# A change to a kernel

A Trainium2 kernel in raw Bass for eight cores. Each change is traced through the code before it is run; then its result is given, and at the end why.

## The inputs

From the reference program:

~~~python
kernel_name = 'mk_macaron_d1_jaxref_1024_1448ea'
def setup_inputs(seed: int = 0):
    np.random.seed(seed)
    _w = jnp.asarray
    def _L0_attn_setup():
        import jax, jax.numpy as jnp
        import numpy as np
        DIM = 1024
        DIM_HEAD = 128
        HEADS = 8
        DIM_INNER = DIM_HEAD * HEADS
        key = jax.random.key(seed)
        k_x, k_qkv, k_out = jax.random.split(key, 3)
        x = jax.random.normal(k_x, (2, 2048, DIM), dtype=jnp.float32)
        gamma = jnp.ones((DIM,), dtype=jnp.float32)
        w_qkv = jax.random.uniform(k_qkv, (DIM_INNER * 3, DIM), dtype=jnp.float32, minval=-1.0, maxval=1.0) / np.sqrt(DIM)
        w_out = jax.random.uniform(k_out, (DIM, DIM_INNER), dtype=jnp.float32, minval=-1.0, maxval=1.0) / np.sqrt(DIM_INNER)
        return {'x': x, 'gamma': gamma, 'w_qkv': w_qkv, 'w_out': w_out}
    _L0_attn_in = _L0_attn_setup()
    def _L0_ffn_setup():
        import jax, jax.numpy as jnp
        import numpy as np
        LORA_DIM = 16
        LORA_TOKEN_INDEX = 1
        B, S, D, H = (4, 2048, 1024, 4096)
        key = jax.random.key(seed)
        ks = jax.random.split(key, 6)
        x = jax.random.normal(ks[0], (B, S, D), dtype=jnp.float32)
        W1 = jax.random.normal(ks[1], (H, D), dtype=jnp.float32) * 0.02
        b1 = jnp.zeros((H,), dtype=jnp.float32)
        W2 = jax.random.normal(ks[2], (D, H), dtype=jnp.float32) * 0.02
        b2 = jnp.zeros((D,), dtype=jnp.float32)
        scale = jnp.asarray(0.001, dtype=jnp.float32)
        return {'x': x, 'W1': W1, 'b1': b1, 'W2': W2, 'b2': b2, 'scale': scale}
    _L0_ffn_in = _L0_ffn_setup()
    _d = {
        "L0_attn_x": _L0_attn_in["x"],
        "L0_attn_gamma": _L0_attn_in["gamma"],
        "L0_attn_w_qkv": _L0_attn_in["w_qkv"],
        "L0_attn_w_out": _L0_attn_in["w_out"],
        "L0_ffn_W1": _L0_ffn_in["W1"],
        "L0_ffn_b1": _L0_ffn_in["b1"],
        "L0_ffn_W2": _L0_ffn_in["W2"],
        "L0_ffn_b2": _L0_ffn_in["b2"],
        "L0_ffn_scale": _L0_ffn_in["scale"],
    }
    _x0 = _d["L0_attn_x"]
    _d["L0_attn_x"] = jax.random.normal(jax.random.fold_in(jax.random.key(seed), 1), (16, 2048, 1024), dtype=_x0.dtype)
    del _x0
    return _d
~~~

## The kernel

This version passes the check below. Parts that the changes do not touch are left out, as marked.

~~~python
import contextlib
import numpy as np
import ml_dtypes
import concourse.bass as bass
import concourse.mybir as mybir
F32 = mybir.dt.float32
BF16 = mybir.dt.bfloat16
AF = mybir.ActivationFunctionType
ALU = mybir.AluOpType
AX = mybir.AxisListType
bfnp = ml_dtypes.bfloat16
DM = 1024
S = 2048
BPC = 2
H = 4096
CC = 8
HC = 32
DH = 128
HEADS = 8
# ... lines 20 to 48 left out
        self.sem, self.step, self.known = sem, step, known
# ... lines 50 to 54 left out
    def at(self, key):
        return self.known[key] if self.known is not None else 1
COMPUTE_SIGS = (
    "sum_mm", "sq_mm", "tr_mm", "even_mm", "h_mm", "m_mm", "proj_mm", "nrm_mm", "s_mm", "rs_mm", "pv_mm", "op_mm",
    "sq", "musq", "lnv", "rstd", "lt_ev", "odd", "gelu", "ev", "proj_ev", "nsq", "bnd_mm", "nmask", "nln", "nsqrt", "exp", "b2h",
    "add", "var", "sub", "xnd", "nmax", "nprod", "nneg", "recip", "hi", "lo", "comb", "take", "oaev", "resa", "wbt", "zero",
    "tsum", "ssum", "rad", "rap", "addp", "xnp",
)
DMA_SIGS = ("ini", "late", "xs0", "xs1", "xs2", "fl0", "fl1", "wc0", "wc1", "wc2", "last") + tuple(
    f"xl{i}" for i in range(8)) + tuple(f"st{i}" for i in range(8)) + tuple(
    f"sp{i}" for i in range(4)) + tuple(f"rl{i}" for i in range(3))
def fresh(st, seq, ti):
    return ti == 0 and not (st == "f1" and seq > 0)
def quads(st, seq, ti, p):
    if ti == 1 and p == 0:
        return [(n, nh) for nh in range(2) for n in range(3)] + [(3, 0), (3, 1)]
    if fresh(st, seq, ti) and p == 0:
        first = [(0, 0), (1, 0), (0, 1), (1, 1)]
    else:
        first = [(0, 0), (0, 1), (1, 0), (1, 1)]
    return first + [(n, nh) for n in range(2, 4) for nh in range(2)]
def next_norms(st, seq, ti):
    if ti == 0:
        return (st, seq, NT), (st, seq, NT + 512)
    if st == "f1":
        return ("at", seq, 0), ("at", seq, 512)
    if seq + 1 < BPC:
        return ("f1", seq + 1, 0), ("f1", seq + 1, 512)
    return None
AT_SLABS = [(hh, n) for hh in range(NHALF) for n in (2, 0, 1)] + [(0, 3), (1, 3)]
FEED = [(seq, st, idx) for seq in range(BPC) for st in ("f1", "f2") for idx in range(16)]
RAW_POS = (0, 1, 2, 0, 1, 0, 2, 1)
SUM_POS = {4: 2, 5: 1, 6: 0, 7: 2}
SUMS = ("S2", "S1", "S3", "S4")
PRODUCTS = ((0, "raw", 0, 0), (1, "raw", 1, 1), (0, "sum", 0, 4), (2, "sum", 1, 3),
            (0, "sum", 2, 5), (2, "sum", 3, 2), (0, "raw", 3, 6))
OUT_OF = ((0, 0), (0, 0), (0, 1), (1, 1), (1, 1), (0, 1), (1, 0))
FINAL_POS = {(0, 0): 1, (0, 1): 5, (1, 0): 6, (1, 1): 4}
NE = 6
def slot_of(st, seq, pos):
    return (pos - seq - (st == "f2")) % 3
def dram_slab(idx):
    p, n = divmod(idx, 8)
    return 2 * n + p if n < 4 else 8 + 4 * p + n - 4
def ev_no(f, ti, p, j, pos):
    return EV_NO[f, ti, p, j, pos]
EVICTED = ((0, 2, 3, 4), (0, 2, 3, 4, 6))
ON_DVE = ((1, 5, 6), (1, 5))
BIASED = (0, 2, 4, 6)
EV_KEYS = [((st, seq), ti, p, j, pos) for seq in range(BPC) for st in ("f1", "f2") for ti in range(2)
           for p in range(2) for j in range(4) for pos in EVICTED[p]]
EV_NO = {key: n for n, key in enumerate(EV_KEYS)}
AHEAD = 3
UNITS = [(h, qb) for h in range(HEADS) for qb in range(4)]
FIRST = [("v", 0, t) for t in range(8)]
FIRST += [(kind, h, nb) for kind in "qk" for h in range(2) for nb in range(2)]
FIRST += [("q", 0, 2), ("k", 0, 2), ("q", 1, 2), ("k", 1, 2)] + [("v", 0, t) for t in range(8, 12)]
FIRST += [("q", 0, 3), ("k", 0, 3)] + [("v", 0, t) for t in range(12, 16)] + [("q", 1, 3), ("k", 1, 3)]
LATER = []
for _h in range(2, HEADS):
    LATER += [(kind, _h, nb) for kind in "qk" for nb in range(4)]
# ... lines 116 to 128 stand in the diff
        self.due = later
    def hurry(self, ui):
        self.items += [item for t, item in self.due if item[0] in ("comb", "tail") and item[3] == ui]
        self.due = [d for d in self.due if not (d[1][0] in ("comb", "tail") and d[1][3] == ui)]
    def add(self, item, time):
        self.items.append(item)
        self.now += time
        self.settle()
    def after(self, time, item):
        self.due.append((self.now + time, item))
    def half(self, kind, h, nb, half):
        self.open = half == 0
# ... lines 141 to 156 stand in the diff
        for half in range(2):
            o.half(*group, half)
    later = [group + (half,) for group in LATER for half in range(2)]
    ops = [("op", 0, oc, half) for oc in range(OPS) for half in range(2)]
    scored, g = [], 0
    for ui, (h, qb) in enumerate(UNITS):
        nkt = qb * 4 + 4
        todo = [(ui, kt) for kt in range(len([1 for u, _, _ in scored if u == ui]), nkt)]
        if ui + 1 < len(UNITS):
            todo += [(ui + 1, kt) for kt in range(AHEAD)]
        put = 0
        for kt in range(nkt):
            while todo and len(scored) <= AHEAD:
                u, k = todo.pop(0)
                o.add(("s",) + UNITS[u] + (k, g, u), 0.2)
                scored.append((u, k, g))
                g += 1
            u, k, gi = scored.pop(0)
            assert (u, k) == (ui, kt)
            o.add(("pv", h, qb, kt, gi, ui), 0.25)
            if kt == 1:
                o.hurry(ui - 1)
            if kt % 8 == 7 or kt == nkt - 1:
                o.add(("sum", h, qb, kt // 8, gi, ui), 0.25 * (kt % 8 + 1) / 4)
            while put < (HALVES[h][qb] * (kt + 1) + nkt - 1) // nkt:
                o.half(*(ops if h == HEADS - 1 else later).pop(0))
                put += 1
        if qb > 0:
            o.items.append(("split", h, qb, ui))
            o.after(2.0, ("comb", h, qb, ui))
            o.after(2.0, ("tail", h, qb, ui))
        else:
            o.items.append(("tail", h, qb, ui))
# ... lines 190 to 195 stand in the diff
AT_MEAN = {5: 1024, 9: 1536}
AT_MUSQ = {5: 1024, 9: 1536}
AT_RSTD = {6: 1024, 13: 1536}
SCHED = attn_order()
S_BANK = (0, 1, 2)
SUM_OF = {i[4]: (i[5], i[3] // 8) for i in SCHED if i[0] == "pv"}
RING = 12
LAST_G = {i[5]: i[4] for i in SCHED if i[0] == "pv"}
LAST_PROJ = [i[1:4] for i in SCHED if i[0] == "proj"][-1]
def emit(tables):
    nc = bass.Bass("TRN2", target_bir_lowering=False, dynamic_dma_scratch_size=8192)
    C = host_constants()
    xT = nc.dram_tensor("xT", [BPC, CC, 128, S], F32, kind="ExternalInput").ap()
    outT = nc.dram_tensor("outT", [BPC, CC, 128, S], F32, kind="ExternalOutput").ap()
    wall = nc.dram_tensor("wall", [NSLAB, 128, SLABW], F32, kind="ExternalInput").ap()
    smallh = nc.dram_tensor("smallh", [128, SM_W], F32, kind="ExternalInput").ap()
    kept = nc.dram_tensor("kept", [2 * BPC, 16, 128, SLABW], BF16).ap()
    consts = {k: nc.inline_tensor(v, name=k).ap() for k, v in C.items()}
    with contextlib.ExitStack() as ctx:
        def sb(name, shape, dtype):
            return ctx.enter_context(nc.sbuf_tensor(name, shape, dtype))
        R = sb("R", [128, CC * S], F32)
        arena = sb("arena", [128, HC * NT], BF16)
        xn = sb("xn", [128, CC * S], BF16)
        wb = [sb(f"wb{i}", [128, SLABW], BF16) for i in range(3)]
        tA = sb("tA", [128, 512], F32)
        tB = sb("tB", [128, 512], F32)
        rstd = sb("rstd", [128, 512], F32)
        tC = sb("tC", [128, 512], F32)
        sqt = sb("sqt", [128, 1024], BF16)
        pb = sb("pb", [128, 512 * RING], BF16)
        lt = sb("lt", [128, DM], BF16)
        oddc = [sb(f"oddc{i}", [128, 64], F32) for i in range(2)]
        small = sb("small", [128, SM_W], F32)
        b2half = sb("b2half", [128, CC], F32)
        ident = sb("ident", [128, 128], BF16)
        meanb = sb("meanb", [128, 128], BF16)
        onesb = sb("onesb", [128, 128], BF16)
        meanf = sb("meanf", [128, 128], F32)
        partb = sb("partb", [128, 128], BF16)
        tri = sb("tri", [128, 128], BF16)
        cols = sb("cols", [128, 6], F32)
        nrm = sb("nrm", [128, 2], F32)
        nrd = sb("nrd", [128, 8], F32)
        nrx = sb("nrx", [128, 4], F32)
        negm = sb("negm", [128, HEADS], F32)
        b1c = small[:, SM_B1:SM_B1 + HC]
        gamc = small[:, SM_GAM:SM_GAM + CC]
        scol = small[:, SM_SCALE:SM_SCALE + 1]
        F = [xn[:, 8192 + 4096 * i: 12288 + 4096 * i].bitcast(F32) for i in range(2)]
        nsq = [t[:, 256 * i: 256 * (i + 1)].bitcast(BF16) for t in (tC, rstd) for i in range(2)]
        hi, lo = sqt[:, 0:512], sqt[:, 512:1024]
# ... lines 248 to 258 left out
        def xsl(st, cc, n0, w=512):
# ... lines 260 to 273 left out
        def r_ready(e, st, seq, n0, cc):
            if st == "f1" and seq == 0:
                name = ("xs0", "xs1", "xs2", "xs2")[n0 // 512]
                e.wait_ge(g[name].sem, g[name].at(7 if name == "xs2" else 3))
            elif st == "f1":
                for c in range(CC):
                    e.wait_ge(g[f"xl{c}"].sem, g[f"xl{c}"].at((seq, n0 // NT)))
            elif st == "at":
                added(e, seq, "f1", cc, n0)
# ... lines 283 to 289 left out
        def qcol(h, nb):
            return (QO0 + h * S if h < 5 else V0 + (h - 5) * S) + nb * 512
# ... lines 292 to 295 left out
        def ln_places(st, n0):
            if (st, n0) == ("at", 1536):
                return tB, tA, rstd, 6, 4
            if (st, n0) in (("f1", 0), ("f1", NT), ("at", 0), ("f2", 512), ("f2", NT)):
# ... lines 300 to 307 left out
        def summed_on_dve(st, seq, n0):
            return (st, seq) == ("f1", 0) and n0 < NT or st == "at" and n0 >= NT
        def odd_at(st, seq):
            return oddc[(2 * seq + (st == "f2")) % 2]
        def released(st, seq, ti, p, n):
            f = (st, seq)
            before = (f, ti, p - 1) if p else (f, ti - 1, 1) if ti else (("f2", seq - 1), 1, 1) if st == "f1" else None
# ... lines 315 to 334 left out
        def stored(e, feed, n_over):
            seq, st, idx = feed
            e.wait_ge(g[f"sp{n_over % 4}"].sem, g[f"sp{n_over % 4}"].at((seq, st, n_over)))
        def attn_slab(e, seq, hh, n):
            m = AT_SLABS.index((hh, n))
# ... lines 340 to 342 left out
        def tensor_program(pe):
# ... lines 344 to 348 left out
            def ln_mean(st, seq, n0):
                k = (st, seq, n0)
                src, _, _, b, _ = ln_places(st, n0)
# ... lines 352 to 357 left out
            def ln_square(st, seq, n0, cc):
# ... lines 359 to 362 left out
                pe.wait_ge(g["sq"].sem, g["sq"].at((k, cc)))
# ... lines 364 to 374 left out
            def even_row(feed, half):
                seq, st, idx = feed
                p, n = divmod(idx, 8)
# ... lines 378 to 385 left out
                freed[4] = ("wbt", (feed, half if n >= 4 else 1))
            def weights(st, seq, ti, p, n, half):
                if ti == 0:
                    pe.wait_ge(g["wbt"].sem, g["wbt"].at(((seq, st, 8 * p + n), half)))
# ... lines 390 to 392 left out
            def side(st, seq, ti, p, slot):
# ... lines 394 to 413 left out
                if a[0] == "f1" and a[2] == 0:
                    if slot == 46:
                        turn_tokens("f1", a[1])
                    if slot == 49:
                        even_row((a[1], "f1", 0), 0)
# ... lines 419 to 463 left out
            def start():
                for cc in range(CC):
                    ln_square("f1", 0, 0, cc)
                ln_mean("f1", 0, 0)
                for cc in range(CC):
                    ln_square("f1", 0, 512, cc)
                turn_tokens("f1", 0)
                even_row((0, "f1", 0), 0)
                ln_mean("f1", 0, 512)
            def attn(seq):
                wo = {}
                def out_projection(qb, oc, b, f0, f1):
# ... lines 476 to 479 left out
                    for f8 in range(f0, f1):
# ... lines 481 to 484 left out
                    if f1 == 2 * HPH:
                        m.then_inc(g["op_mm"].sem, g["op_mm"].up((seq, qb, oc)))
                        freed[b] = ("resa", (seq, oc, qb * 512))
                pe.wait_ge(g["late"].sem, g["late"].at("all"))
                turn, scoring, groups = 0, False, 0
                for item in SCHED:
                    what = item[0]
                    if what in ("proj", "op", "norm", "bound"):
                        rot = (6, 7) if scoring else (0, 1, 2)
                        b = rot[turn % len(rot)]
                    if what == "proj":
                        _, kind, h, nb, half = item
                        if half == 0:
# ... lines 498 to 505 left out
                            wt = attn_slab(pe, seq, h // (1 if kind == "v" else 4), "qkv".index(kind))
                            pe.wait_ge(g["xnd"].sem,
                                       g["xnd"].at(("at", seq, (nb // 4 if kind == "v" else nb) * 512, CC - 1)))
                        for cc in range(4 * half, 4 * half + 4):
                            if kind == "v":
                                m = pe.matmul(ps[b][:, :], xsl("at", cc, nb * 128, 128),
                                              wt[:, cc * 512:(cc + 1) * 512], start=(cc == 0), stop=(cc == CC - 1))
                            else:
                                c0 = cc * 512 + (h % 4) * 128
                                m = pe.matmul(ps[b][:, :], wt[:, c0:c0 + 128], xsl("at", cc, nb * 512),
                                              start=(cc == 0), stop=(cc == CC - 1))
                        if half == 1:
                            m.then_inc(g["proj_mm"].sem, g["proj_mm"].up((seq, kind, h, nb)))
                            freed[b] = ("proj_ev", (seq, kind, h, nb))
                            turn += 1
                    elif what == "op":
                        _, _, qb, oc, half = item
# ... lines 523 to 526 left out
                    elif what == "norm":
                        _, kind, h = item
# ... lines 529 to 535 left out
                    elif what == "bound":
                        h = item[1]
# ... lines 538 to 543 left out
                    elif what == "s":
                        _, h, qb, kt, gi, ui = item
# ... lines 546 to 563 left out
                    elif what == "pv":
                        _, h, qb, kt, gi, ui = item
# ... lines 566 to 575 left out
                    elif what == "sum":
                        _, h, qb, batch, gi, ui = item
# ... lines 578 to 592 left out
                    elif what == "comb":
                        _, h, qb, ui = item
# ... lines 595 to 621 left out
            for seq in range(BPC):
                if seq == 0:
                    start()
                ffn("f1", seq)
                attn(seq)
                ffn("f2", seq)
        def scalar_program(act):
            held = {}
            def free(name):
                for s, k in held.get(name, ()):
                    act.wait_ge(g[s].sem, g[s].at(k))
            def ln_square(st, seq, n0, cc):
# ... lines 634 to 637 left out
                act.activation(sqt[:, pr * 512:(pr + 1) * 512], rsl(cc, n0), AF.Square).then_inc(
                    g["sq"].sem, g["sq"].up((k, cc)))
                held[f"sqt{pr}"] = [("sq_mm", (k, cc))]
            def ln_musq(st, seq, n0):
                k = (st, seq, n0)
                _, mus, _, b, _ = ln_places(st, n0)
# ... lines 644 to 647 left out
            def ln_rstd(st, seq, n0):
                k = (st, seq, n0)
                _, mus, dev, _, _ = ln_places(st, n0)
# ... lines 651 to 658 left out
                if (st, n0) != ("at", NT):
                    held["tA"] = last
                    held["rstd"] = last
# ... lines 662 to 664 left out
            def tokens(st, seq):
# ... lines 666 to 674 left out
                held["lt"] = [("even_mm", (last, 1))]
                held[f"odd{(2 * seq + (st == 'f2')) % 2}"] = [("wbt", (last, 1))]
# ... lines 677 to 684 left out
            def ffn(st, seq):
                f = (st, seq)
                for ti in range(2):
                    for p in range(2):
# ... lines 689 to 701 left out
                        for j in range(4):
                            for pos, (bank, _, _, _) in enumerate(PRODUCTS):
# ... lines 704 to 719 left out
            def side(st, seq, ti, p, slot):
# ... lines 721 to 736 left out
                if a[0] == "f1" and a[2] == 0 and slot == 47:
                    tokens("f1", a[1])
            def attn(seq):
                turn, scoring, groups = 0, False, 0
                for item in SCHED:
                    what = item[0]
                    if what == "s" and not scoring:
                        scoring, turn = True, 0
                        for name, pos in (("rad", 5), ("rap", 6)):
                            act.wait_ge(g[name].sem, g[name].at((("f1", seq), 1, 1, 3, pos)))
                    if what == "norm" or what == "bound" or (what == "op" and item[4] == 1):
                        turn += 1
                    if what == "proj" and item[4] == 1:
                        _, kind, h, nb, half = item
# ... lines 751 to 753 left out
                        act.wait_ge(g["proj_mm"].sem, g["proj_mm"].at((seq, kind, h, nb)))
                        if kind == "q":
                            if h >= 5 and nb == 0:
                                act.wait_ge(g["pv_mm"].sem, g["pv_mm"].at((seq, LAST_G[15])))
                            i = act.mul(arena[:, qcol(h, nb):qcol(h, nb) + 512], ps[b][:, :], float(SCALE_ATTN))
                        elif kind == "k":
                            if h >= 3 and nb == 0:
                                act.wait_ge(g["pv_mm"].sem, g["pv_mm"].at((seq, LAST_G[4 * (h - 3) + 3])))
                            i = act.copy(arena[:, kcol(h, nb * 512):kcol(h, nb * 512) + 512], ps[b][:, :])
                        else:
                            i = act.copy(arena[:, vcol(h, nb):vcol(h, nb) + 512], ps[b][:, :])
                        i.then_inc(g["proj_ev"].sem, g["proj_ev"].up((seq, kind, h, nb)))
# ... lines 766 to 774 left out
                    elif what == "root":
                        h = item[1]
# ... lines 777 to 782 left out
                    elif what == "s":
                        _, h, qb, kt, gi, ui = item
# ... lines 785 to 793 left out
                held["rstd"] = [("nrm_mm", (seq, "k", HEADS - 1))]
                held["sqt0"] = held["sqt1"] = [("comb", (seq, 31))]
                front("f2", seq)
            act.wait_ge(g["ini"].sem, g["ini"].at("all"))
            for seq in range(BPC):
                if seq == 0:
                    front("f1", 0)
                    act.mul(b2half[:, :], small[:, SM_B2:SM_B2 + CC], 0.5).then_inc(g["b2h"].sem, g["b2h"].up(0))
                    act.wait_ge(g["b2h"].sem, g["b2h"].at(0))
                ffn("f1", seq)
                attn(seq)
                ffn("f2", seq)
        def vector_program(dve):
            held = {}
            def free(name):
                for s, k in held.get(name, ()):
                    dve.wait_ge(g[s].sem, g[s].at(k))
            def ln_add(st, seq, n0, j):
# ... lines 812 to 815 left out
                if j == 0:
                    if t is tB:
                        free("tB")
                        held["tB"] = [("sum_mm", k)]
# ... lines 820 to 829 left out
            def ln_var(st, seq, n0):
# ... lines 831 to 833 left out
                _, mus, _, _, b = ln_places(st, n0)
                dve.tensor_sub(mus[:, :], ps[b][:, :], mus[:, :]).then_inc(g["var"].sem, g["var"].up(k))
            def ln_one(st, seq, n0, cc):
                k = (st, seq, n0)
                _, _, dev, b, _ = ln_places(st, n0)
# ... lines 839 to 846 left out
                held["tB"] = [("xnp" if on_pool(st, n0) else "xnd", (st, seq, n0, CC - 1))]
                if dev is tC:
                    held["tC"] = held["tB"]
# ... lines 850 to 861 left out
            def make(feed, half):
                seq, st, idx = feed
                p, n = divmod(idx, 8)
                if half == 0 or n >= 4:
                    dve.wait_ge(g["even_mm"].sem, g["even_mm"].at((feed, half)))
                if half == 0:
# ... lines 868 to 871 left out
                    over = {1: 8 * p - 1, 3: 8 * p, 4: 8 * p + 1, 5: 8 * p + 3}.get(n, -1)
                    if over >= 0:
                        stored(dve, feed, over)
# ... lines 875 to 882 left out
                i.then_inc(g["wbt"].sem, g["wbt"].up((feed, half)))
# ... lines 884 to 886 left out
            def weight_sum(f, ti, p, n, what):
# ... lines 888 to 890 left out
                u = SUMS.index(what)
                if what == "S1":
                    if ti == 0:
                        dve.wait_ge(g["wbt"].sem, g["wbt"].at((feed, 1)))
                        stored(dve, feed, 8 * p + (2 if n == 4 else n - 1))
# ... lines 896 to 923 left out
            def residual_add(f, ti, p, j, pos):
                st, seq = f
                oc, nh = 2 * j + OUT_OF[pos][0], OUT_OF[pos][1]
                r = rsl(oc, ti * NT + nh * 512)
                key = (f, ti, p, j, pos)
                if pos in (1, 5):
                    dve.wait_ge(g["rap"].sem, g["rap"].at((f, ti, p, j, {1: 0, 5: 2}[pos])))
                dve.wait_ge(g["m_mm"].sem, g["m_mm"].at(key))
                b = 3 if PRODUCTS[pos][0] == 0 and j % 2 == 1 else PRODUCTS[pos][0]
                dve.scalar_tensor_tensor(r, ps[b][:, :], 0.5, r, ALU.mult, ALU.add).then_inc(
                    g["rad"].sem, g["rad"].up(key))
            def ffn(st, seq):
                f = (st, seq)
                for ti in range(2):
                    norms = next_norms(st, seq, ti)
                    for p in range(2):
                        feed = [(seq, st, 8 * p + n) for n in range(8)] + [(seq, st, 8)]
                        new = ti == 0
                        a, b = norms if norms is not None and p == 1 else (None, None)
                        if ti == 1 and p == 0:
                            ln_apply(st, seq, NT + 512)
                        if new:
                            if p == 0 and fresh(st, seq, ti):
                                if st == "f1":
                                    ln_var(st, seq, 512)
                                make_slab(feed[1])
                                for cc in range(4 if st == "f2" else 0, CC):
                                    ln_one(st, seq, 512, cc)
                            else:
                                make_slab(feed[1])
                            make_slab(feed[2])
                        act_sums(f, ti, p, 0)
                        if new:
                            make_slab(feed[3])
                        act_sums(f, ti, p, 1)
                        if a:
                            ln_var(*a)
                        if new:
                            make_slab(feed[4])
                        act_sums(f, ti, p, 2)
                        weight_sums(f, ti, p, 4)
                        weight_sum(f, ti, p, 4, "S4")
                        act_sums(f, ti, p, 3)
                        if b:
                            ln_var(*b)
                            held["xn"] = [("h_mm", (f, ti, p, 3, 1, 3))]
                        if a and not new:
                            apply = [[(a, c) for c in range(4)], [(a, c) for c in range(4, 8)],
                                     [(b, c) for c in range(4)], [(b, c) for c in range(4, 8)]]
                        elif a:
                            apply = [[], [(a, c) for c in range(3)], [(a, c) for c in range(3, 6)],
                                     [(a, c) for c in range(6, 8)]]
                        else:
                            apply = [[], [], [], []]
                        for j in range(4):
# ... lines 979 to 992 stand in the diff
                                make_slab((a[1], "f1", 0))
                            if new and j < 3:
                                make(feed[5 + j], 1)
                            if new and j == 3 and p == 0:
                                make(feed[8], 1)
                            residual_add(f, ti, p, j, 1)
                            if j < 3:
                                weight_sums(f, ti, p, 5 + j)
                            for k, c in todo[2:]:
                                ln_one(*k, c)
                            if j == 3:
                                residual_add(f, ti, p, j, 5)
                                if p == 0:
                                    residual_add(f, ti, p, j, 6)
            def start():
                ln_sum("f1", 0, 0)
                ln_var("f1", 0, 0)
                ln_apply("f1", 0, 0)
                ln_sum("f1", 0, 512)
                make_slab((0, "f1", 0))
            def attn(seq):
                def residual(qb, oc, b):
                    dve.wait_ge(g["op_mm"].sem, g["op_mm"].at((seq, qb, oc)))
                    dve.tensor_add(rsl(oc, qb * 512), rsl(oc, qb * 512), ps[b][:, :]).then_inc(
                        g["resa"].sem, g["resa"].up((seq, oc, qb * 512)))
                held["xn"] = []
                ln_sum("at", seq, 1024)
                ln_sum("at", seq, 1536)
                ln_var("at", seq, 1024)
                for cc in range(CC):
                    ln_one("at", seq, 1024, cc)
                    if cc == 3:
                        ln_var("at", seq, 1536)
                ln_apply("at", seq, 1536)
                held["nsq"] = [("xnd", ("at", seq, 1536, CC - 1))]
                turn, scoring = 0, False
                for item in SCHED:
                    what = item[0]
                    if what == "s" and not scoring:
                        scoring, turn = True, 0
                    if what in ("op", "norm", "bound"):
                        rot = (6, 7) if scoring else (0, 1, 2)
                        b = rot[turn % len(rot)]
                    if what == "proj":
                        turn += item[4]
                    elif what == "op" and item[4] == 1:
                        turn += 1
                        residual(item[2], item[3], b)
                    elif what == "sq":
                        _, kind, h, nb = item
                        dve.wait_ge(g["proj_ev"].sem, g["proj_ev"].at((seq, kind, h, nb)))
                        if nb == 0:
                            free("nsq")
                            held["nsq"] = [("nrm_mm", (seq, kind, h))]
                        c0 = qcol(h, nb) if kind == "q" else kcol(h, nb * 512)
                        dve.tensor_mul(nsq[nb], arena[:, c0:c0 + 512], arena[:, c0:c0 + 512]).then_inc(
                            g["nsq"].sem, g["nsq"].up((seq, kind, h, nb)))
                    elif what == "norm":
                        _, kind, h = item
                        w = "qk".index(kind)
# ... lines 1053 to 1057 left out
                        if kind == "q" and held.get("nrd"):
                            dve.wait_ge(g["bnd_mm"].sem, g["bnd_mm"].at(held["nrd"]))
                        dve.tensor_scalar_mul(nrd[:, 4 * w:4 * w + 4], cols[:, 2:6], nrm[:, w:w + 1]).then_inc(
                            g["nmask"].sem, g["nmask"].up((seq, kind, h)))
                        held["nrd"] = (seq, h)
                    elif what == "bound":
                        h = item[1]
# ... lines 1065 to 1071 left out
                    elif what == "shift":
                        h = item[1]
# ... lines 1074 to 1078 left out
                    elif what == "split":
                        _, h, qb, ui = item
# ... lines 1081 to 1084 left out
                    elif what == "tail":
                        _, h, qb, ui = item
# ... lines 1087 to 1101 left out
                held["tB"] = [("oaev", (seq, 31))]
                held["tC"] = [("nrm_mm", (seq, "k", HEADS - 1))]
                held["xn"] = [("proj_mm", (seq,) + LAST_PROJ)]
# ... lines 1105 to 1123 left out
            for seq in range(BPC):
                if seq == 0:
                    start()
                ffn("f1", seq)
                attn(seq)
                ffn("f2", seq)
        def gpsimd_program(pool):
            def ln_sum(st, seq, n0, j):
                k = (st, seq, n0)
                t = ln_places(st, n0)[0]
                if j == 0 and st == "f2" and n0 == 0:
                    pool.wait_ge(g["nrm_mm"].sem, g["nrm_mm"].at((seq, "k", HEADS - 1)))
                if j == 0 and st == "f2" and n0 == 512:
                    pool.wait_ge(g["oaev"].sem, g["oaev"].at((seq, 31)))
                if j == 0:
                    r_ready(pool, st, seq, n0, 0)
                r_ready(pool, st, seq, n0, j + 1)
                if j == 0:
                    i = pool.tensor_add(t[:, :], rsl(0, n0), rsl(1, n0))
                else:
                    pool.wait_ge(g["addp"].sem, g["addp"].at((k, j - 1)))
                    i = pool.tensor_add(t[:, :], t[:, :], rsl(j + 1, n0))
                i.then_inc(g["addp"].sem, g["addp"].up((k, j)))
            def ln_scale(st, seq, n0, cc):
                t = ln_temps(st, n0)[cc % 2]
                dev = ln_places(st, n0)[2]
                pool.wait_ge(g["sub"].sem, g["sub"].at(((st, seq, n0), cc)))
                pool.tensor_mul(xsl(st, cc, n0), t[:, :], dev[:, :]).then_inc(
                    g["xnp"].sem, g["xnp"].up((st, seq, n0, cc)))
            def residual_add(f, ti, p, j, pos):
                st, seq = f
                oc, nh = 2 * j + OUT_OF[pos][0], OUT_OF[pos][1]
                r = rsl(oc, ti * NT + nh * 512)
                key = (f, ti, p, j, pos)
                if pos == 4:
                    pool.wait_ge(g["rap"].sem, g["rap"].at((f, ti, p, j, 3)))
                elif p == 1:
                    name, before = {0: ("rad", 1), 2: ("rad", 5), 3: ("rap", 4), 6: ("rad", 6)}[pos]
                    pool.wait_ge(g[name].sem, g[name].at((f, ti, 0, j, before)))
                pool.wait_ge(g["ev"].sem, g["ev"].at(key))
                pool.tensor_add(r, r, evt[ev_no(*key) % NE][:, :]).then_inc(g["rap"].sem, g["rap"].up(key))
            def attn_weights(seq, m):
                slot = slot_of("at", seq, m)
                if m < 3:
                    sig, key = "m_mm", (("f1", seq), 1, 1) + ((2, 5), (3, 6), (3, 5))[m]
                else:
                    sig, key = at_released(seq, m - 3)
                pool.wait_ge(g[sig].sem, g[sig].at(key))
                ld = g[f"wc{slot}"]
                pool.dma_start(wb[slot][:, :], wall[16 + 4 * AT_SLABS[m][0] + AT_SLABS[m][1]],
                               max_dma_last_dim=4096).then_inc(ld.sem, ld.up((seq, m)))
            def store(seq, ti, oc):
                added(pool, seq, "f2", oc, ti * NT)
                added(pool, seq, "f2", oc, ti * NT + 512)
                st = g[f"st{oc}"]
                pool.dma_start(outT[seq][oc][:, ti * NT:(ti + 1) * NT], rsl(oc, ti * NT, NT)).then_inc(
                    st.sem, st.up((seq, ti)))
            def refill(seq, ti, oc):
                st, ld = g[f"st{oc}"], g[f"xl{oc}"]
                pool.wait_ge(st.sem, st.at((seq, ti)))
                pool.dma_start(rsl(oc, ti * NT, NT), xT[seq + 1][oc][:, ti * NT:(ti + 1) * NT]).then_inc(
                    ld.sem, ld.up((seq + 1, ti)))
            def ffn(st, seq):
                f = (st, seq)
                for ti in range(2):
# ... lines 1189 to 1197 stand in the diff
                                    ln_sum(*n, j)
                        apply = [[], [], [], []]
                        if a and on_pool(a[0], a[2]):
                            apply = [[], [(a, c) for c in range(3)], [(a, c) for c in range(3, 6)],
                                     [(a, c) for c in range(6, 8)]]
                        for j in range(4):
                            todo = list(apply[j])
                            for pos in EVICTED[p]:
                                residual_add(f, ti, p, j, pos)
                                if todo:
                                    n, c = todo.pop(0)
                                    ln_scale(*n, c)
                            for n, c in todo:
# ... lines 1211 to 1225 stand in the diff
                for m in range(1, 8):
                    attn_weights(seq, m)
                for n0 in (0, 512):
                    for j in range(7):
                        ln_sum("f2", seq, n0, j)
                ffn("f2", seq)
            for oc in range(CC):
                pool.wait_ge(g[f"st{oc}"].sem, g[f"st{oc}"].n)
        def sync_program(sp):
            R3 = R[:, :].rearrange("p (cc s) -> p cc s", cc=CC)
            def x_block(blk):
                for c in range(4):
                    s = g[f"xs{blk}"]
                    sp.dma_start(R3[:, 2 * c:2 * c + 2, blk * 512:(blk + 1) * 512],
                                 xT[0][2 * c:2 * c + 2, :, blk * 512:(blk + 1) * 512].rearrange(
                                     "c p s -> p c s")).then_inc(s.sem, s.up(c))
            x_block(0)
            ini = g["ini"]
            for dst, src in ((meanb, consts["mean_bf"]), (meanf, consts["mean_f32"]), (cols, consts["cols_f32"]),
                             (ident, consts["ident_bf"]), (small, smallh)):
                sp.dma_start(dst[:, :], src).then_inc(ini.sem, ini.up("all"))
            def keep(feed):
                seq, st, idx = feed
                sp.wait_ge(g["wbt"].sem, g["wbt"].at((feed, 1)))
                sg = g[f"sp{idx % 4}"]
                slot = slot_of(st, seq, RAW_POS[idx % 8])
                sp.dma_start(kept[2 * seq + (st == "f2")][idx], wb[slot][:, :]).then_inc(sg.sem, sg.up(feed))
            def again(seq, st, idx):
# ... lines 1254 to 1262 stand in the diff
            for k, feed in enumerate(FEED):
                seq, st, idx = feed
                if k == 1:
                    x_block(1)
                    late = g["late"]
                    for dst, src in ((onesb, consts["ones_bf"]), (partb, consts["part_bf"]), (tri, consts["tri_bf"])):
                        sp.dma_start(dst[:, :], src).then_inc(late.sem, late.up("all"))
                if 2 <= k < 2 + CC:
                    s = g["xs2"]
                    sp.dma_start(rsl(k - 2, NT, NT), xT[0][k - 2][:, NT:S]).then_inc(s.sem, s.up(k - 2))
                for half in range(2):
                    if k > 0:
                        sp.wait_ge(g["wbt"].sem, g["wbt"].at((FEED[k - 1], half)))
                    if st == "f2" and idx == 0:
                        sp.wait_ge(g["proj_mm"].sem, g["proj_mm"].at((seq,) + LAST_PROJ))
                    ld = g[f"fl{half}"]
                    sp.dma_start(F[half][:, :], wall[dram_slab(idx)][:, half * 2048:(half + 1) * 2048]).then_inc(
                        ld.sem, ld.up(feed))
                if idx > 0:
                    keep(FEED[k - 1])
                if idx == 15:
                    keep(feed)
                    for i in range(16):
                        again(seq, st, i)
            last = g["last"]
            for oc in range(CC):
                for nh in range(2):
                    n0 = NT + nh * 512
                    added(sp, BPC - 1, "f2", oc, n0)
                    sp.dma_start(outT[BPC - 1][oc][:, n0:n0 + 512], rsl(oc, n0)).then_inc(last.sem, last.up((oc, nh)))
            sp.wait_ge(last.sem, last.n)
        with nc.Block() as block:
            block.tensor(tensor_program)
            block.scalar(scalar_program)
            block.vector(vector_program)
            block.gpsimd(gpsimd_program)
            block.sync(sync_program)
        counts = {name: s.seen for name, s in g.items()}
    return nc, counts
def build():
    _, counts = emit({})
    nc, _ = emit(counts)
    return nc
def weight_slabs(w_qkv, w_out, w1, w2):
    f32 = np.float32
    out = np.empty((NSLAB, 128, SLABW), f32)
    out[0:8] = np.asarray(w1, f32).reshape(8, 512, CC, 128).transpose(0, 3, 2, 1).reshape(8, 128, SLABW)
    out[8:16] = np.asarray(w2, f32).reshape(4, 2, 128, 4, 2, 2, 2, 128).transpose(4, 0, 7, 1, 5, 6, 3, 2).reshape(8, 128, SLABW)
    qkv = np.asarray(w_qkv, f32).reshape(3, 2, 512, CC, 128).transpose(1, 0, 4, 3, 2).reshape(2, 3, 128, SLABW)
    wo = np.asarray(w_out, f32).reshape(DM, 2, 4, 128).transpose(1, 3, 2, 0).reshape(2, 128, SLABW)
    for hh in range(NHALF):
        out[16 + hh * 4:19 + hh * 4] = qkv[hh]
        out[19 + hh * 4] = wo[hh]
    return out
def shard_inputs(L0_attn_x, L0_attn_gamma, L0_attn_w_qkv, L0_attn_w_out,
# ... lines 1318 to 1330 left out
    for core in range(x.shape[0] // BPC):
        xs = x[core * BPC:(core + 1) * BPC]
        xTc = np.ascontiguousarray(xs.transpose(0, 2, 1)).reshape(BPC, CC, 128, S)
        maps.append({**com, "xT": xTc})
    return maps
def gather_outputs(results):
    outs = []
    for r in results:
        o = np.asarray(r["outT"]).reshape(BPC, DM, S).transpose(0, 2, 1)
# ... lines 1340 to 1347 left out
~~~

## The check

Each version is built for the chip and then run in the instruction-level simulator with its race detector on. The run must end, and the outputs must be finite and agree with the reference within bounds. A version can fail by a data race, a semaphore race, a deadlock, NaN or inf, wrong values, a read of memory that it has not written, or a refusal by the build. The simulator fills memory that was never written with NaN and refuses most reads of bytes that still belong to an earlier tile.

## Change 1, to the kernel above

~~~diff
--- before.py
+++ after.py
@@ -116,13 +116,19 @@
     LATER += [("v", 1, t) for t in {2: range(2), 3: range(2, 4), 4: range(4, 16)}.get(_h, ())]
 HALVES = [(6, 4, 5, 5)] * 5 + [(6, 3, 4, 3), (6, 3, 3, 0), (0, 0, 6, 10)]
 OPS = sum(HALVES[-1]) // 2
+NORM_AFTER = (3.5, 6, 7, 7, 7, 4.5, 5, 3.5)
+BOUND_AFTER = ((5.5, 7, 8.5), (10, 12, 13.5), (10.5, 12.5, 14), (10.5, 12.5, 14), (10.5, 12.5, 14), (7.5, 8.5, 9.5), (8, 9.5, 10.5),
+               (6, 7.5, 8.5))
 class Order:
     def __init__(self):
         self.items, self.now, self.due, self.open = [], 0.0, [], False
     def settle(self):
         later = []
         for t, item in sorted(self.due, key=lambda d: d[0]):
-            if t <= self.now and not (self.open and item[0] in ("norm", "bound")):
+            held = self.open and item[0] in ("norm", "bound")
+            held |= item[0] in ("bound", "root", "shift") and any(
+                i[0] in ("norm", "bound", "root") and i[-1] == item[-1] for _, i in later)
+            if t <= self.now and not held:
                 self.items.append(item)
             else:
                 later.append((t, item))
@@ -141,16 +147,15 @@
         self.add(("op" if kind == "op" else "proj", kind, h, nb, half), 1.0)
         if half == 1 and kind in "qk":
             if h >= 2:
-                self.after((4.0, 2.5, 1.5, 1.5)[nb], ("sq", kind, h, nb))
+                self.after((6.0, 4.5, 3.0, 1.5)[nb], ("sq", kind, h, nb))
             elif nb == 3:
                 for i in range(4):
                     self.after(1.5, ("sq", kind, h, i))
             if nb == 3:
-                late = 1.5 if 2 <= h < 5 else 0
-                self.after(3.5 + late, ("norm", kind, h))
+                self.after(NORM_AFTER[h], ("norm", kind, h))
                 if kind == "k":
-                    for t, what in ((5.5, "bound"), (7, "root"), (8.5, "shift")):
-                        self.after(t + 2 * late, (what, h))
+                    for t, what in zip(BOUND_AFTER[h], ("bound", "root", "shift")):
+                        self.after(t, (what, h))
 def attn_order():
     o = Order()
     for group in FIRST:
@@ -190,6 +195,8 @@
     assert not later and not ops and not scored
     o.now += 100
     o.settle()
+    for h in range(HEADS):
+        assert o.items.index(("root", h)) < [i[:4] for i in o.items].index(("s", h, 0, 0))
     return o.items
 AT_SQ_ACT = {g: ((1024, 1536)[g // 4], 2 * (g % 4)) for g in range(8)}
 AT_SQ_PE = {g + 2: v for g, v in AT_SQ_ACT.items()}
@@ -979,14 +986,14 @@
                             todo = list(apply[j])
                             if j > 0:
                                 weight_sum(f, ti, p, 4 + j, "S4")
+                            if j > 0:
+                                residual_add(f, ti, p, j - 1, 5)
+                                if p == 0:
+                                    residual_add(f, ti, p, j - 1, 6)
                             if new and j < 3:
                                 make(feed[5 + j], 0)
                             if new and j == 3 and p == 0:
                                 make(feed[8], 0)
-                            if j > 0:
-                                residual_add(f, ti, p, j - 1, 5)
-                                if p == 0:
-                                    residual_add(f, ti, p, j - 1, 6)
                             for k, c in todo[:2]:
                                 ln_one(*k, c)
                             if j == 3 and a and a[0] == "f1" and a[2] == 0:
@@ -1189,9 +1196,16 @@
                     norms = next_norms(st, seq, ti)
                     for p in range(2):
                         a, b = norms if norms is not None and p == 1 else (None, None)
-                        if st == "f2" and ti == 1 and p == 0 and seq + 1 < BPC:
-                            refill(seq, 0, 6)
-                            refill(seq, 0, 7)
+                        if st == "f2" and ti == 1 and p == 0:
+                            for oc in range(CC):
+                                store(seq, 0, oc)
+                            if seq + 1 < BPC:
+                                for oc in range(CC):
+                                    refill(seq, 0, oc)
+                        if st == "f1" and seq > 0 and ti == 0 and p == 0:
+                            pool.wait_ge(g["wbt"].sem, g["wbt"].at(((seq, "f1", 2), 1)))
+                            for oc in range(CC):
+                                refill(seq - 1, 1, oc)
                         if a:
                             for n in (a, b):
                                 for j in range(7):
@@ -1211,15 +1225,9 @@
                                 ln_scale(*n, c)
                             if a and a[0] == "at" and j == 2:
                                 attn_weights(seq, 0)
-                            if st == "f2" and p == 1 and (seq + 1 < BPC or ti == 0):
+                            if st == "f2" and ti == 1 and p == 1 and seq + 1 < BPC:
                                 store(seq, ti, 2 * j)
                                 store(seq, ti, 2 * j + 1)
-                                if seq + 1 < BPC and j > 0:
-                                    refill(seq, ti, 2 * j - 2)
-                                    refill(seq, ti, 2 * j - 1)
-                if st == "f2" and seq + 1 < BPC:
-                    refill(seq, 1, 6)
-                    refill(seq, 1, 7)
             pool.memset(lt[:, :], 0.0).then_inc(g["zero"].sem, g["zero"].up(0))
             for seq in range(BPC):
                 ffn("f1", seq)
@@ -1254,9 +1262,10 @@
                 p, n = divmod(idx, 8)
                 sig, key = released(st, seq, 1, p, n)
                 sp.wait_ge(g[sig].sem, g[sig].at(key))
-                if idx == 0:
-                    for i in range(12, 16):
-                        stored(sp, (seq, st, i), i)
+                stored(sp, (seq, st, idx), idx)
+                if idx < 3:
+                    over = (13, 15, 14)[idx]
+                    stored(sp, (seq, st, over), over)
                 slot = slot_of(st, seq, RAW_POS[n])
                 ld = g[f"rl{slot}"]
                 sp.dma_start(wb[slot][:, :], kept[2 * seq + (st == "f2")][idx]).then_inc(ld.sem, ld.up((seq, st, idx)))
~~~

### Trace

**Step 1. Hunks in order.**
- Constants and `settle`: `bound`, `root`, `shift` of a head stay back while an earlier item of that head is due.
- `half`: new delays for `sq` (buffers `nsq`, in tC and rstd), `norm`, `bound`, `root`, `shift`.
- `attn_order`: an assert that each `root` precedes that head's first `s`.
- Vector `ffn`: `residual_add(j - 1, 5)` and `(j - 1, 6)` move ahead of `make(..., 0)`.
- GpSimd `ffn`: f2's ti 0 stores and refills move to ti 1, p 0; refills of ti 1 move to the next f1, after a `wbt` wait. R, `st*`, `xl*`.
- Sync `again`: per-slab `stored` waits replace four waits at idx 0. `wb`, `kept`, `sp0..3`.

**Step 2. Does the new assert hold?** Projection halves for heads 2 to 7 number 20, 20, 40, 16, 16, 16; `HALVES` for heads 0 to 6 gives 20×5+16+12 = 128.

The tightest is head 7. Its last half is number 128, at kt 8 of unit (6,2): (3·9+11)//12 = 3. What remains there is 3·0.45+0.25 = 1.6. Each kt scores three ahead, so `("s",7,0,0)` comes at kt 13 of (6,3), after 13·0.45+0.5 = 6.35 more. The clock then reads 7.95; root is due at 7.5 and no group is open. It holds.

Head 5 ends at half 96, kt 0 of (4,3). Later halves fall at kt 3, 6, 9, 12. Bound (7.5) meets the open group closed at kt 12, clock 9.9; bound, root and shift are then appended in that order, and `s` follows at kt 13. Heads 0 to 4 and 6 have far more room.

**Step 3. Can the bound chain invert, or a bank go wrong?** `due` is sorted, so norm is examined before bound. A held norm enters `later`, and `i[-1] == item[-1]` then holds the others of that head. Norm and bound still cannot fall between two halves of a group, so `rot[turn % len(rot)]` agrees on the engines that replay SCHED. This closes.

**Step 4. Can a norm overtake its squares?** For h ≥ 2, block 0 is due at 6.0, and block 3, at least six units later, 1.5 after itself. Norm follows block 3 by at least 3.5. Every `sq` therefore precedes its own norm.

**Step 5. Can Vector block on `nsq` forever?** At nb 0, `free("nsq")` waits for `nrm_mm` of the previous kind. For head 1, q block 3 ends at 0, k block 3 at 2; k's squares are due at 3.5 but q's norm only at 6. Scoring starts at 2, and the add that takes the clock to 4.05 appends the squares. The norm is appended at 7.95, when a group closes. Vector thus stands at `sq k 1 0` until TensorE reaches `norm q 1`.

Between them TensorE has head-2 projections, and `s` and `pv` of unit (0,0). Projection banks are freed by ScalarE's `proj_ev`. Shift of head 0 is due 8.5 after k block 3 of head 0, while q block 3 of head 1 ends 10 after it, so it precedes the blocked `sq`. The first `sum` is at kt 3, after the norm. TensorE arrives, and the result is a stall.

For later heads k's first square is due at least 8 after q's last half against 7 or less for the norm; an open group may delay a norm by a unit or two. A `split` and its `comb` in that window would make a cycle. The score and tail bodies are left out, so only a small doubt stays.

**Step 6. `nrd` and `nrx` reuse.** The vector norm of q, h+1 waits `bnd_mm` of h. Bound h is due at most 10.5 after k's end; the next q norm is at least 8+7 after it in the middle heads, and head 0's bound is 5.5 against 16. Bound comes first.

**Step 7. Moved residual adds.** For j = 1 the order is now S4 sum of slab 5, adds (0,5) and, if p is 0, (0,6), then `make(feed[6], 0)`. The adds wait `m_mm` of j 0 and `rap` of pos 2. Those products use slab 4, built before the loop. At j = 3 the adds are for j 2 and slab 6. No operand comes from the postponed slab. Could TensorE have its half-1 `even_row` before product (j-1, 6)? That row would wait for `wbt` of half 0 and lock. The slots are left out, so this cannot be settled; no printed line places it there.

**Step 8. Stores and refills of ti 0.** `store(seq,0,oc)` waits through `added` for the final adds. The GpSimd ones precede it on its queue; on GpSimd the Vector ones wait only for `rap` values already posted. `refill` then waits `st` at (seq,0) before overwriting R. For the last sequence only the stores remain, and Sync stores ti 1.

**Step 9. Refill of ti 1.** It waits `wbt` of (1,"f1",2), made by Vector at the head of f1 before `act_sums`. That slab needs Sync's feed and TensorE's even row, not GpSimd's f1 adds. Its consumer, the norm of NT, is taken on GpSimd in p 1, later. Could (1,1) increments satisfy an `xl` wait for (1,0)? GpSimd itself waited `xl` for all eight in `ln_sum`, and Vector finished both norms of ti 0 before making slab 2. Ordered.

**Step 10. `again`.** RAW_POS for idx 13, 14, 15 is 0, 2, 1; reloads 0, 1, 2 go to positions 0, 1, 2 and wait 13, 15, 14: each matches the last `keep` read of its slot. Slab 12's position 1 was covered by the n = 5 sum waiting `stored` 12. Each reload also waits its own store, as the DMA rule on dependent transfers in the Trainium skill requires.

Four keeps share `sp0`: idx 0, 4, 8, 12. Can idx 4 fill idx 0's count? Vector waits `stored` 0 at n = 3, before `wbt` 4 lets keep 4 issue. A middle pair, 6 and 10, is separated by the n = 7 sum's `stored` 6; 11 and 15 by n = 5's `over` = 11. The counts belong to one DMA at a time, and all 16 are awaited before the next stage's keeps.

**Step 11. Weighing.** No fault follows from the printed lines. The riskiest new access is the reload into `wb` while a keep may still read it, closed by `over = (13, 15, 14)[idx]`. The residual doubt is a lock through the unseen even-row slots or a displaced square. A pass is forecast.

Verdict before the run: it passes the check (chance of passing: 81 in 100).

### Result

The version passed the check.

## Why change 1 passed

A near version deadlocked:

~~~text
DeadlockException: Deadlock detected!
simulate(): machine quiescent with 5 timeline(s) still parked — deadlock:
  Core 0: ACT waits for DVE, DVE waits for ACT.
  Core 0: ACT is stuck at I-18852 (EventSemaphore, just before kernel.py:782): nprod (Sem133) is 12 and must be >= 14. DVE I-23933 (TensorReduce, kernel.py:1071) would add 1, but comes 3 instructions after I-23930, where DVE is stuck; 19 more instructions would add to it.
[cut]
~~~

From that version to this one:

~~~diff
--- before.py
+++ after.py
@@ -126,5 +126,8 @@
         later = []
         for t, item in sorted(self.due, key=lambda d: d[0]):
-            if t <= self.now and not (self.open and item[0] in ("norm", "bound")):
+            held = self.open and item[0] in ("norm", "bound")
+            held |= item[0] in ("bound", "root", "shift") and any(
+                i[0] in ("norm", "bound", "root") and i[-1] == item[-1] for _, i in later)
+            if t <= self.now and not held:
                 self.items.append(item)
             else:
~~~

The easiest place to break is the order of `bound`, `root` and `shift` for one head. The rule comes from the code: `self.open` holds back only `norm` and `bound`, and each engine follows SCHED in order.

Head 6 shows it. Its k ends with half 112, at kt 6 of (5,2); set that clock to 0. Half 115 opens a group at kt 5 of (5,3), taking the clock to 8.7, and the group closes at kt 10, at 12.45. `bound`, due at 8, is held throughout. Without the added lines `root` (9.5) is appended at 9.6 and `shift` (10.5) at 10.55, both before `bound`.

The near version's message fits. `nprod` stands at 12, two for each of heads 0 to 5, and ACT needs 14. The DVE TensorReduce that would add to it comes 3 instructions after I-23930, where DVE waits for ACT. That instruction is likely head 6's `shift`, waiting for `root`; the message does not name it.

Head 5 inverts less: `root` goes out at 8.65, but `bound` and `shift` follow in order at 9.9, so DVE can still serve ACT.

In this version `held |= item[0] in ("bound", "root", "shift") and any(` finds the waiting `bound` in `later` and keeps the order `bound`, `root`, `shift`.

The trace in hindsight. The forecast was right. Step 3 decided it: a held item in `later` holds the rest of its head. The trace did not work out head 6, and its last step named the `wb` reload as the riskiest access instead.

Step 2 is false in "Heads 0 to 4 and 6 have far more room". Head 6's `root` is appended at 12.45 and `("s",6,0,0)` follows at kt 13 of (5,3), with the clock at 13.35 before it: 0.9 of room, against 0.45 for head 7. "The tightest is head 7" is false too: by the step's own figures head 5's `root` goes out at 9.9, when kt 12's half closes the group, and `("s",5,0,0)` is the next item that moves the clock, so it has no room at all. In step 5 the list of what TensorE has before the norm omits `s` items of unit (0,1), which are scored ahead at kt 1 and kt 2.

The pass settles, for the simulator, the doubts of step 5 (a lock through displaced squares) and step 7 (the even-row slots); both rested on left-out lines. Step 8 rested on the left-out body of `added`. A chip run is not run.

To carry over. When delays in a generated schedule change and only some items of a dependent chain can be held back, run each head's clock through the open groups and check that no later item of the chain is appended before a held one.
